# A change to a kernel

A Trainium2 kernel in raw Bass. Each change is traced through the code before it is run; then its result is given, and at the end why.

## The kernel

This version passes the check below. Parts that the changes do not touch are left out, as marked.

~~~python
from contextlib import ExitStack
import math
import concourse.bass as bass
from concourse import mybir
F32 = mybir.dt.float32
F32R = mybir.dt.float32r
I32 = mybir.dt.int32
U32 = mybir.dt.uint32
ALU = mybir.AluOpType
ACT = mybir.ActivationFunctionType
AX_X = mybir.AxisListType.X
P = 128
BANK = 512
MAGIC = 12582912.0
LN2_HI, LN2_LO = 0.693145751953125, 1.42860682030941723e-6
TWO_PI = (6.28125, 0.0019350051879882812, 3.0199157663446e-07)
BIG = 3.0e38
def resid_stack_kernel(nc, x, lengths, languages, labels, codebook, log_dt, C_ri, log_A_real, A_imag, D_skip,
                       W1, Wr, A_lang, B_lang, W2, A_lab, B_lab, W3, scale_log, A3_lora, B3_lora, out):
    B, H, L = x.shape
    N = A_imag.shape[1]
    NC = L // P
    E, R, _ = A_lang.shape
    ER = E * R
    NL, _, RL = A_lab.shape
    LR = NL * RL
    R3 = A3_lora.shape[0]
    K_CODES = codebook.shape[0]
    HB = 2
    TILES = H // HB
    SPAN = 32
    LOWC = ER + E + LR
    C_H, C_LOG, C_LOW = L, L + ER, L + ER + E
    MW = L + LOWC
    EW = L + ER
    KP = 2 * P
    PARTS = P // SPAN
    MULT = SPAN + 2 * PARTS + 2
    assert (B, N, ER, LR, HB * B, L // SPAN) == (64, 64, 128, 160, P, SPAN)
    MT = EW // P
    kpad = nc.dram_tensor("kpad", [H, 2, KP], F32, kind="Internal").ap()
    cursor = [(nc.sbuf_base + 31) // 32 * 32]
    def place(name, shape, dt, at=None):
        off = cursor[0] if at is None else at
        size = 4 * math.prod(shape[1:])
        t = nc.alloc_sbuf_tensor_at(name, shape, dt, offset=off)
        cursor[0] = off + (size + 31) // 32 * 32
        return t
    QUARTERS = 4
    QO = L // QUARTERS
    QT_TILES = QO // P
    QCOLS = QT_TILES * L
    ident = place("ident", [P, P], F32)
    iota = place("iota", [P, K_CODES], F32)
# ... lines 55 to 65 left out
    region_carry = cursor[0]
# ... lines 67 to 73 left out
    cursor[0] = after_lowrank
    Bw3 = place("Bw3", [P, NC, 3 * RL], F32)
    A3 = [place("A3a", [P, NC, QO], F32)]
    region_q = cursor[0]
# ... lines 78 to 82 left out
    cb = place("cb", [P, K_CODES], F32)
# ... lines 84 to 89 left out
    scale3 = place("scale3", [P, NC, NC], F32)
    inv_scale3 = place("inv_scale3", [P, NC, NC], F32)
    assert cursor[0] <= nc.sbuf_usable_end, cursor[0]
    E1 = place("E1", [P, NC, EW], F32, at=region_m)
    A2 = place("A2", [P, NC, L], F32)
    LA = place("LA", [P, NC, NL, RL], F32)
    W2s = place("W2s", [P, 2, L], F32)
    B3s = place("B3s", [2 * R3, L], F32R)
    A3hh = place("A3hh", [2 * R3, L], F32R)
    A3lo = place("A3lo", [2 * R3, L], F32R)
    assert cursor[0] <= region_carry, (cursor[0], region_carry)
# ... lines 101 to 107 stand in the diff
    C_U, C_W, C_CHUNK = slice(SPAN, SPAN + PARTS), slice(SPAN + PARTS, SPAN + 2 * PARTS), SPAN + 2 * PARTS
    theta = place("theta", [P, H, MULT], F32, at=region_q)
    turns = place("turns", [P, H, MULT], F32)
    rem = place("rem", [P, H, MULT], F32)
# ... lines 112 to 116 left out
    assert cursor[0] <= region_q + 4 * (5 * QCOLS + 2 * 1024)
    Kh = place("Kh", [H, P], F32R)
    Kl = place("Kl", [H, P], F32R)
    assert cursor[0] <= region_q + 4 * (5 * QCOLS + 2 * 1024)
# ... lines 121 to 133 stand in the diff
    len_i = place("len_i", [P, B], I32)
    len_f = place("len_f", [P, B], F32)
    ids_i = place("ids_i", [P, 2], I32)
    ids_f = place("ids_f", [P, 2], F32)
# ... lines 138 to 141 left out
    codesT = place("codesT", [K_CODES, 3, P], F32)
    sel = place("sel", [K_CODES, K_CODES], F32)
    assert cursor[0] <= region_carry + 4 * NC * EW
    CB = NC * B
    SB = CB - B
# ... lines 147 to 150 left out
    QB = place("QB", [P, HB, PARTS, SPAN], F32, at=at_quant3)
# ... lines 152 to 167 left out
    SL_ROWS = NC // HB
# ... lines 169 to 176 left out
    low3 = place("low3", [P, 3, RL], F32)
    lowTs = place("lowTs", [3 * RL, P], F32R)
    assert cursor[0] <= region_lowrank + 4 * NC * QO, (cursor[0], region_lowrank)
    with ExitStack() as ctx:
        bank = [ctx.enter_context(nc.psum_tensor(f"bank{n}", [P, BANK], F32)) for n in range(8)]
# ... lines 182 to 195 stand in the diff
        kf_ready, kh_ready, kl_ready = sem("kf_ready"), sem("kh_ready"), sem("kl_ready")
        b3_hi, b3_lo = sem("b3_hi"), sem("b3_lo")
        quant_init, quant_done, v_used = sem("quant_init"), sem("quant_done"), sem("v_used")
        qt_full, qt_free, a3_ready = sem("qt_full"), sem("qt_free"), sem("a3_ready")
        m_full, m_taken, m_lo, lowrank_hi, lowrank_lo = sem("m_full"), sem("m_taken"), sem("m_lo"), sem("lowrank_hi"), sem("lowrank_lo")
        passed = {e: sem(f"waits_passed_{e}") for e in ("dve", "pool")}
        def hold(eng, name):
# ... lines 203 to 221 stand in the diff
        M_LAST = mno["m", LAST_Q, 0]
        def m_bank(n):
            return bank[2 + n % 6 if n < M_LAST else 4 + n % 4]
        def m_before(n):
            return max([k + 1 for k in range(n) if m_bank(k) is m_bank(n)], default=0)
        def stage(j):
            return bank[jobno[j] % 2]
        def m_parts(q, mt):
            cols = slice(q * QO, (q + 1) * QO)
# ... lines 231 to 244 left out
        def load_toep(i):
            for k in range(PARTS):
                src = bass.AP(kpad.tensor, HB * i * 2 * KP + P - SPAN * k - SPAN + 1, [[1, SPAN], [KP, 2 * HB], [1, P]])
# ... lines 248 to 265 left out
        with nc.Block() as block:
            @block.sync
            def _(sp):
# ... lines 269 to 272 left out
                def load_q(i):
                    sp.wait_ge(xq_done, HB * i)
                    load_x(i, X, x_loaded)
                def load_T(i):
                    sp.wait_ge(xT_done, HB * i)
                    load_x(i, XT, xt_loaded)
# ... lines 279 to 311 stand in the diff
                sp.wait_ge(consts_ready, 1)
                sp.dma_start(kpad[:, :, 0:P], zpad[:, :, :]).then_inc(kpad_stored, 16)
                sp.dma_start(Drow[:, :], D_skip.rearrange("(a h) -> a h", a=1)).then_inc(ld_d, 16)
                for it in range(NC):
                    sp.dma_start(LA[:, it, :, :], A_lab[:, it * P:(it + 1) * P, :].rearrange("l i r -> i l r")).then_inc(ld_la, 16)
# ... lines 317 to 354 left out
            def _(pool):
# ... lines 356 to 386 left out
                def step(ins):
                    n_step[0] += 1
                    ins.then_inc(pool_step, 1)
                    pool.wait_ge(pool_step, n_step[0])
# ... lines 391 to 398 left out
                pool.affine_select(out=ident[:, :], in_=ident[:, :], compare_op=ALU.not_equal, fill=1.0, base=0,
                                   pattern=[[-1, P]], channel_multiplier=1).then_inc(consts_ready, 1)
                pool.wait_ge(consts_ready, 1)
                def finish_quarter(q):
                    for t in range(QT_TILES):
                        pool.wait_ge(v_used, QT_TILES * q + t + 1)
# ... lines 405 to 430 stand in the diff
                    if j == ("lap", MT - 1):
                        pool.wait_ge(lowrank_hi, 3)
                        pool.tensor_tensor(Ml[:, :, C_H:C_LOW], AT[:, :, :], Mh[:, :, C_H:C_LOW].bitcast(F32), ALU.subtract).then_inc(lowrank_lo, 1)
                        pool.tensor_tensor(Ml[:, :, C_LOW:MW], LAp[:, 0:NC, :], Mh[:, :, C_LOW:MW].bitcast(F32), ALU.subtract).then_inc(lowrank_lo, 1)
                        pool.tensor_tensor(BLl[:, :], LAp[:, NC, :], BLh[:, :].bitcast(F32), ALU.subtract).then_inc(lowrank_lo, 1)
# ... lines 436 to 441 left out
                    elif name == "m":
                        q, mt = which
                        n = mno[j]
                        pool.wait_ge(m_taken, n + 1)
                        rows, hi, lo = m_parts(q, mt)
                        if mt == MT:
                            rows = slice(2 * RL, 3 * RL)
                            lo = hi = hi[2 * RL:3 * RL, :]
                            pool.wait_ge(m_lo, n)
                            pool.wait_ge(a3_ready, QT_TILES * min(q + 2, QUARTERS))
# ... lines 452 to 458 stand in the diff
                            expand_b(0, first=True)
                            pool.wait_ge(qb_step, Q_STEPS)
                        elif j == ("m", LAST_Q, 4):
                            pool.wait_ge(tab_out, 1)
                            expand_c(None, Q_STEPS)
# ... lines 464 to 481 left out
            def _(pe):
                def state_transpose(i, first=False):
# ... lines 484 to 486 left out
                    for hh in range(HB):
                        last = pe.transpose(psZ[0][:, hh * P:(hh + 1) * P], QB[:, hh, :, :].rearrange("p k r -> p (k r)"), ident[:, :])
                    last.then_inc(bT_done, 1)
                def chunk_states(i, hh, first=False):
# ... lines 491 to 495 left out
                    for n, (w, p) in enumerate(PARTS3):
                        last = pe.matmul(psZ[hh][:, 0:SB].rearrange("p (c b) -> p c b", b=B), (Bh, Bl)[w][:, hh, :],
# ... lines 498 to 535 left out
                def low_gated(i):
                    pe.wait_ge(hgTl_done, i + 1)
                    for n, (a, b) in enumerate(((hgTh, BLh), (hgTh, BLl), (hgTl, BLh))):
                        last = pe.matmul(psL[:, ER + E:LOWC], a[:, :], b[:, :], start=False, stop=(n == 2), skip_group_check=True)
# ... lines 540 to 547 left out
                def low_out(i):
                    pe.wait_ge(lowTl_done, i + 1)
                    for nh in range(2):
                        last = pe.matmul(psO[nh][:, :], lowTs[:, :], R2s[:, nh * BANK:(nh + 1) * BANK], start=False, stop=True)
# ... lines 552 to 575 left out
                pe.wait_ge(consts_ready, 1)
                def several(j, count, one):
                    if jobno[j] >= 2:
                        pe.wait_ge(stage_free, jobno[j] - 1)
                    for n in range(count):
                        last = one(stage(j), n)
# ... lines 582 to 590 stand in the diff
                        pe.wait_ge(b3_lo, 2)
                        pe.wait_ge(a3_pad, 1)
                    o = (q * QT_TILES + t) * P
                    cols = slice(half * BANK, (half + 1) * BANK)
                    factors = ((B3s[:, o:o + P], A3hh[:, cols]), (B3s[:, o:o + P], A3lo[:, cols]))
                    several(("delta", q, n), 2, lambda ps, m: pe.matmul(ps[:, :], *factors[m], start=(m == 0), stop=(m == 1)))
                def w2t(ot, half):
# ... lines 598 to 601 left out
                def codes_t():
                    pe.wait_ge(places_ready, 1)
                    src = (cbw[:, 3, :], tau[:, 0:K_CODES], cb[:, :])
                    several(("codesT",), 3, lambda ps, n: pe.transpose(ps[0:K_CODES, n * P:(n + 1) * P], src[n], ident[:, :]))
                def codes():
# ... lines 607 to 609 left out
                def nat4_t():
                    pe.wait_ge(nat4_ready, 1)
                    several(("nat4",), 4, lambda ps, n: pe.transpose(ps[:, n * H:(n + 1) * H], nat4[:, n, :], ident[0:H, 0:H]))
                def at(g):
                    if g == 0:
                        pe.wait_ge(ld_rank, 48)
                    several(("at", g), 4, lambda ps, n: pe.transpose(
# ... lines 617 to 632 stand in the diff
                                             start=(it == 0), stop=(it == NC - 1))
                    last.then_inc(qt_full, 1)
                def lap(mt):
                    if mt == 0:
                        pe.wait_ge(ld_la, 16 * NC)
# ... lines 638 to 640 left out
                def a3(q, n):
# ... lines 642 to 645 left out
                def kern():
# ... lines 647 to 649 left out
                    for h in range(H):
                        last = pe.matmul(bank[2][0:SPAN, PARTS * h:PARTS * (h + 1)], Vt[:, h, :], X1T[:, h, 0:PARTS], start=True, stop=True)
                    last.then_inc(kern_full, 1)
                def kern_transpose():
                    pe.wait_ge(kf_ready, 1)
                    for k in range(PARTS):
                        last = pe.transpose(bank[3][0:H, k * SPAN:(k + 1) * SPAN], Kt[:, k, :], ident[0:SPAN, 0:SPAN])
                    last.then_inc(kernT_full, 1)
                def m(q, mt):
                    n = mno[("m", q, mt)]
                    if mt == 0:
                        pe.wait_ge(stage_free, jobno[("a3", q, 3)] + 1)
                        pe.wait_ge(a3_ready, QT_TILES * (q + 1))
                        if q == 0:
                            pe.wait_ge(qt_free, NC)
                            pe.wait_ge(bw_ready, 3)
                    if m_before(n):
                        pe.wait_ge(m_taken, m_before(n))
                    rows = 3 * RL if mt == MT else P
                    for kt in range(NC):
# ... lines 670 to 676 stand in the diff
                    do[name](*which)
                    if j == ("m", LAST_Q, 4):
                        state_transpose(0, first=True)
                    elif j == ("m", LAST_Q, 5):
# ... lines 681 to 703 left out
            def _(act):
                def x_hi(i, hh, first=False):
# ... lines 706 to 708 left out
                    cols = slice(hh * B, (hh + 1) * B)
# ... lines 710 to 785 left out
                def step(ins):
                    n_step[0] += 1
                    ins.then_inc(act_step, 1)
                    act.wait_ge(act_step, n_step[0])
                def take(j, out, in_, scale=1.0):
                    act.wait_ge(stage_full, jobno[j] + 1)
                    act.activation(out, in_, ACT.Copy, scale=scale).then_inc(stage_free, 1)
                def sines(k):
                    act.wait_ge(tab_rem, k + 1)
                    rows = slice(k * HH, (k + 1) * HH)
# ... lines 796 to 802 left out
                def state_columns():
# ... lines 804 to 808 left out
                    for hh, rows in enumerate((lo_n, hi_n)):
                        for n, (t, scale) in enumerate(((pow_r, 1.0), (pow_i, 1.0), (pow_i, -1.0))):
                            last = act.activation(coef[rows, :, :, n], t[rows, hh:H:HB, C_CHUNK:MULT], ACT.Copy, scale=scale)
                    last.then_inc(cols_ready, 1)
                def kernel_rows():
# ... lines 814 to 819 stand in the diff
                    step(act.activation(nat[:, 4, :], nat[:, 3, :], ACT.Sin, scale=0.5))
                    step(act.activation(nat[:, 5, :], nat[:, 3, :], ACT.Abs))
                    act.activation(nat[:, 6, :], nat[:, 5, :], ACT.Sin, bias=half_pi[0:H, 0:1], scale=-0.5).then_inc(nat_sin, 1)
                def init_quarter(q):
                    act.activation(qq[q][:, :, :].rearrange("p t k -> p (t k)"), cb[:, 0:1].to_broadcast([P, QCOLS]), ACT.Copy).then_inc(quant_init, 1)
# ... lines 825 to 849 stand in the diff
                        take(j, tabs[:, :, :], stage(j)[:, 0:4 * H].rearrange("p (q h) -> p q h", q=4))
                    elif name == "at":
                        g = which[0]
                        take(j, AT[:, 4 * g:4 * g + 4, 0:ER], stage(j)[:, :].rearrange("p (c e) -> p c e", c=4))
                    elif name == "wrt":
                        take(j, AT[:, :, ER:ER + E], stage(j)[:, 0:NC * E].rearrange("p (c e) -> p c e", c=NC))
                    elif name == "qt":
                        kt = which[0]
                        if kt == 2:
                            act.wait_ge(bw_ready, 3)
                            act.wait_ge(kpad_stored, 16)
                            act.wait_ge(early_done, 1)
                        s = 2 + 3 * (kt % 2)
                        act.wait_ge(qt_full, kt + 1)
# ... lines 864 to 871 stand in the diff
                        if mt == MT - 1:
                            act.wait_ge(stage_free, jobno[j] + 1)
                            act.activation(Mh[:, :, C_H:C_LOW], AT[:, :, :], ACT.Copy).then_inc(lowrank_hi, 1)
                            act.activation(Mh[:, :, C_LOW:MW], LAp[:, 0:NC, :], ACT.Copy).then_inc(lowrank_hi, 1)
                            act.activation(BLh[:, :], LAp[:, NC, :], ACT.Copy).then_inc(lowrank_hi, 1)
# ... lines 877 to 881 left out
                    else:
                        q, mt = which
                        n = mno[j]
                        rows, hi, _ = m_parts(q, mt)
                        act.wait_ge(m_full, n + 1)
                        act.activation(hi, m_bank(n)[rows, 0:QO], ACT.Copy)
                        if n == 0:
                            act.wait_ge(lowrank_lo, 3)
# ... lines 890 to 898 stand in the diff
                        elif j == ("m", LAST_Q, 3):
                            for hh in range(HB):
                                x_hi(0, hh, first=True)
# ... lines 902 to 932 left out
            def _(dve):
# ... lines 934 to 958 left out
                LEVELS = ((0, ODD, BEFORE_ODD), (1, slice(3, 4), slice(1, 2)), (1, slice(5, 6), slice(3, 4)), (0, EVEN, BEFORE_EVEN))
# ... lines 960 to 992 left out
                    def step(ins):
                        done[0] += 1
                        ins.then_inc(gate_step, 1)
                        dve.wait_ge(gate_step, GATE_STEPS * i + done[0])
# ... lines 997 to 1074 left out
                def step(ins):
                    n_step[0] += 1
                    ins.then_inc(dve_step, 1)
                    dve.wait_ge(dve_step, n_step[0])
                def exp_to(dst, src, rows, w):
                    t = [ex[0:rows, n, 0:w] for n in range(6)]
                    bits = ex_bits[0:rows, 0:w]
                    step(dve.tensor_scalar(t[0], src, -87.0, 88.0, ALU.max, ALU.min))
                    step(dve.tensor_scalar(t[1], t[0], 1.0 / math.log(2.0), MAGIC, ALU.mult, ALU.add))
                    step(dve.tensor_scalar(t[2], t[1], MAGIC, None, ALU.subtract))
                    step(dve.scalar_tensor_tensor(t[3], t[2], -LN2_HI, t[0], ALU.mult, ALU.add))
                    step(dve.scalar_tensor_tensor(t[4], t[2], -LN2_LO, t[3], ALU.mult, ALU.add))
                    step(dve.tensor_scalar(t[5], t[4], 1.0 / math.factorial(7), None, ALU.mult))
                    for n in range(6, 0, -1):
                        step(dve.scalar_tensor_tensor(t[5], t[5], 1.0 / math.factorial(n), t[4], ALU.add, ALU.mult))
                    step(dve.tensor_scalar(t[5], t[5], 1.0, None, ALU.add))
                    step(dve.tensor_scalar(bits, t[2], 127.0, float(1 << 23), ALU.add, ALU.mult))
                    step(dve.tensor_tensor(dst, t[5], bits.bitcast(F32), ALU.mult))
                def reduce_angle(dst, ang, tmp):
                    step(dve.tensor_scalar(tmp, ang, 1.0 / (2 * math.pi), MAGIC, ALU.mult, ALU.add))
                    step(dve.tensor_scalar(tmp, tmp, MAGIC, None, ALU.subtract))
                    step(dve.scalar_tensor_tensor(dst, tmp, -TWO_PI[0], ang, ALU.mult, ALU.add))
                    step(dve.scalar_tensor_tensor(dst, tmp, -TWO_PI[1], dst, ALU.mult, ALU.add))
                    return dve.scalar_tensor_tensor(dst, tmp, -TWO_PI[2], dst, ALU.mult, ALU.add)
# ... lines 1099 to 1126 left out
                dve.tensor_scalar(places, places, 1.0, None, ALU.subtract).then_inc(places_ready, 1)
                for n, (lo_part, raw, hi_part) in enumerate(((B3s[R3:2 * R3, :], B3raw[R3:2 * R3, :], B3s[R3:2 * R3, :]),
                                                             (A3lo[0:R3, :], A3raw[0:R3, :], A3hh[0:R3, :]))):
                    dve.wait_ge(b3_hi, n + 1)
                    dve.tensor_tensor(lo_part, raw, hi_part.bitcast(F32), ALU.subtract).then_inc(b3_lo, 1)
# ... lines 1132 to 1191 stand in the diff
                step(dve.tensor_copy(held[:, 0:1], cb[:, 0:1]))
                step(dve.tensor_copy(held[:, 1:K_CODES], kept_code[:, 0:K_CODES - 1]))
                step(dve.tensor_tensor(kept_code, kept_code, held, ALU.subtract))
                rise = kept_code
                n_kept = dve.value_load(n_steps[0:1, 0:1], min_val=0, max_val=K_CODES - 1)
                CH = step_t.shape[2]
# ... lines 1198 to 1200 left out
                def rise_from(k, at, vf, qf, first):
# ... lines 1202 to 1208 left out
                    for c in range(n_ch):
                        cols = slice(c * CH, (c + 1) * CH)
                        dve.wait_ge(dve_step, at + c + 1)
                        dve.tensor_tensor(qf[:, cols], qf[:, cols], step_t[:, c, :], ALU.add).then_inc(dve_step, 1)
                per = 2 * n_ch
                groups = QT_TILES * NC
                for q in range(QUARTERS):
                    tiles = slice(q * QT_TILES, (q + 1) * QT_TILES)
                    vf, df, qf = (t[:, :, :].rearrange("p t k -> p (t k)") for t in (vq, dq[q % 2], qq[q]))
# ... lines 1218 to 1223 stand in the diff
                        step(dve.tensor_tensor(vq[:, t, :], vq[:, t, :], dq[q % 2][:, t, :], ALU.add))
                    step(dve.tensor_tensor(vg, vg, inv_g, ALU.mult))
                    dve.wait_ge(quant_init, q + 1)
                    base = n_step[0]
# ... lines 1228 to 1255 left out
                def angles(half):
                    rows = slice(half * HH, (half + 1) * HH)
# ... lines 1258 to 1343 left out
    shape = inputs["x"].shape
# ... lines 1345 to 1348 left out
~~~

## The check

Each version is built for the chip and then run in the instruction-level simulator with its race detector on. The run must end, and the outputs must be finite and agree with the reference within bounds. A version can fail by a data race, a semaphore race, a deadlock, NaN or inf, wrong values, a read of memory that it has not written, or a refusal by the build. The simulator fills memory that was never written with NaN and refuses most reads of bytes that still belong to an earlier tile. The race detector takes semaphore waits and drains, with what follows from them, as order. Queue order serves between TensorE's matmuls and transposes, except in the row-tile case below; on another engine it does not order a compute instruction's write after an earlier compute instruction's read, whatever the distance. It also counts as data races, when nothing orders them, two engines on one PSUM bank and 32-partition quadrant, reads included; two matmuls from different row tiles of one tiling mode into one bank and quadrant; and two Pool instructions in which different Q7 cores both read or both write the same 16 partitions, the cores being counted from each operand's start partition. A wait on an engine's compute instruction covers its earlier compute instructions. Most reads of SBUF or PSUM bytes last written under another tensor's name are refused, padding included.

## Change 1, to the kernel above

~~~diff
--- before.py
+++ after.py
@@ -101,7 +101,9 @@
     A3.append(place("A3b", [P, NC, QO], F32, at=region_lowrank))
     m32 = place("m32", [P, 2, QO], F32)
     assert cursor[0] <= after_lowrank
-    B3n = place("B3n", [P, NC, 2, R3], F32, at=region_q + 4 * (5 * QCOLS + 2 * 1024))
+    B3n = place("B3n", [P, NC, R3], F32, at=region_q + 4 * (5 * QCOLS + 2 * 1024))
+    nat = place("nat", [H, 16, N], F32)
+    assert cursor[0] <= region_q + 4 * (6 * QCOLS + 2 * 1024)
     B3raw = place("B3raw", [2 * R3, L], F32, at=region_q + 4 * (6 * QCOLS + 2 * 1024))
     A3raw = place("A3raw", [2 * R3, L], F32)
     HH = H // 2
@@ -121,13 +123,15 @@
     at_turns, at_expo = region_q + 4 * H * MULT, region_q + 12 * H * MULT
     toep = place("toep", [P, HB, 2, P], F32R, at=at_turns)
     Vt = place("Vt", [P, H, SPAN], F32, at=region_q - 4 * NC * QO)
-    nat = place("nat", [H, 16, N], F32, at=region_carry + 4 * 2 * EW)
-    logs = place("logs", [H, 1 + N], F32)
+    logs = place("logs", [H, 1 + N], F32, at=region_q + 4 * (6 * QCOLS + 2 * 1024))
     exps = place("exps", [H, 1 + N], F32)
     c_in = place("c_in", [H, N, 2], F32)
     nat4 = place("nat4", [H, 4, 2 * N], F32)
-    ex = place("ex", [P, 6, H + 1], F32)
-    ex_bits = place("ex_bits", [P, H + 1], I32)
+    nx = place("nx", [H, 7, 1 + N], F32)
+    nx_bits = place("nx_bits", [H, 1 + N], I32)
+    assert cursor[0] <= region_q + 4 * (7 * QCOLS + 2 * 1024)
+    ex = place("ex", [P, 6, NC * NC], F32, at=region_carry + 4 * 2 * EW)
+    ex_bits = place("ex_bits", [P, NC * NC], I32)
     A_nat = place("A_nat", [P, L], F32)
     Wr_nat = place("Wr_nat", [E, L], F32)
     BwIn = place("BwIn", [P, NC, RL], F32)
@@ -182,14 +186,15 @@
         def sem(name):
             return ctx.enter_context(nc.semaphore(name))
         ld_kgen, ld_codes, ld_ids, ld_d = sem("ld_kgen"), sem("ld_codes"), sem("ld_ids"), sem("ld_d")
-        ld_b3, ld_rank, ld_w1, ld_blang, ld_la = sem("ld_b3"), sem("ld_rank"), sem("ld_w1"), sem("ld_blang"), sem("ld_la")
+        ld_b3, ld_a3, ld_rank, ld_blang, ld_la = sem("ld_b3"), sem("ld_a3"), sem("ld_rank"), sem("ld_blang"), sem("ld_la")
+        ld_w1 = [sem(f"ld_w1_block{it}") for it in range(NC)]
         ld_w2, ld_w3 = [sem("ld_w2a"), sem("ld_w2b")], [sem(f"ld_w3_tile{t}") for t in range(QT_TILES)]
         kpad_stored = sem("kpad_stored")
         consts_ready, pool_step, bw_ready, e1_ready, a2_ready = (
             sem("consts_ready"), sem("pool_step"), sem("bw_ready"), sem("e1_ready"), sem("a2_ready"))
         dve_step, act_step, stage_full, stage_free = sem("dve_step"), sem("act_step"), sem("stage_full"), sem("stage_free")
         places_ready, sel_ready, early_done = sem("places_ready"), sem("sel_ready"), sem("early_done")
-        nat_rem, nat_sin, nat4_ready = sem("nat_rem"), sem("nat_sin"), sem("nat4_ready")
+        nat_rem, nat_sin, nat_den, nat_inv, nat4_ready = sem("nat_rem"), sem("nat_sin"), sem("nat_den"), sem("nat_inv"), sem("nat4_ready")
         tab_rem, tab_sin, tab_pow, tab_out = sem("tab_rem"), sem("tab_sin"), sem("tab_pow"), sem("tab_out")
         exp_ready, exp_done, cols_ready, a3_pad = sem("exp_ready"), sem("exp_done"), sem("cols_ready"), sem("a3_pad")
         kern_full, kern_taken, kernT_full = sem("kern_full"), sem("kern_taken"), sem("kernT_full")
@@ -203,19 +208,19 @@
             eng.sem_inc(passed[name], 1)
         def deltas(q):
             return [("delta", q, n) for n in range(2 * QT_TILES)]
-        order = [("b3t", 0), ("b3t", 1), ("codesT",)] + deltas(0) + [("w2t", 0, 0), ("w2t", 0, 1)]
-        between = {0: [("codes",)], 1: [("nat4",), ("at", 0), ("at", 1), ("wrt",)], 2: deltas(1), 5: deltas(2), NC - 1: deltas(3)}
+        order = [("b3t", 0), ("b3t", 1), ("w2t", 0, 0), ("w2t", 0, 1), ("qt0", 0), ("codesT",)] + deltas(0) + [("qt0", 1), ("codes",)]
+        between = {1: [("at", 0), ("at", 1), ("wrt",)], 2: deltas(1), 4: [("nat4",)], 5: deltas(2)}
         for kt in range(NC):
             if kt + 1 < NC:
                 order += [("w2t", kt + 1, 0), ("w2t", kt + 1, 1)]
             order += [("qt", kt)] + between.get(kt, [])
-        order += [("a3", 0, n) for n in range(4)] + [("lap", mt) for mt in range(MT)]
+        order += [("a3", 0, n) for n in range(4)] + [("lap", mt) for mt in range(MT)] + deltas(3)
         for q in range(QUARTERS):
             for mt in range(MT + 1):
                 order += [("m", q, mt)]
-                if q + 1 < QUARTERS and mt in (2, 4, 6, 8):
-                    order += [("a3", q + 1, mt // 2 - 1)]
-        jobs = [j for j in order if j[0] not in ("qt", "m")]
+                if q + 1 < QUARTERS and mt in (3, 5, 7, 8):
+                    order += [("a3", q + 1, (3, 5, 7, 8).index(mt))]
+        jobs = [j for j in order if j[0] not in ("qt0", "qt", "m")]
         jobno = {j: n for n, j in enumerate(jobs)}
         mno = {j: n for n, j in enumerate(j for j in order if j[0] == "m")}
         LAST_Q = QUARTERS - 1
@@ -279,33 +284,33 @@
                 def load_within(i):
                     sp.wait_ge(t0_done, HB * i)
                     load_toep(i)
-                for n in range(2):
-                    sp.dma_start(B3n[:, :, n, :], B3_lora.rearrange("(t p) r -> p t r", p=P)).then_inc(ld_b3, 16)
-                    sp.dma_start(A3raw[n * R3:(n + 1) * R3, :], A3_lora).then_inc(ld_b3, 16)
-                sp.dma_start(cb[:, :], bass.AP(codebook.tensor, 0, [[0, P], [1, K_CODES]])).then_inc(ld_codes, 16)
-                sp.dma_start(scale3[:, :, :], scale_log.rearrange("(t p) g a -> p t (g a)", p=P)).then_inc(ld_codes, 16)
-                sp.dma_start(logs[:, 0:1], log_dt.rearrange("(h a) -> h a", a=1)).then_inc(ld_kgen, 16)
-                sp.dma_start(logs[:, 1:1 + N], log_A_real).then_inc(ld_kgen, 16)
-                sp.dma_start(nat[:, 0, :], A_imag).then_inc(ld_kgen, 16)
-                sp.dma_start(c_in[:, :, :], C_ri).then_inc(ld_kgen, 16)
-                for ot in range(NC):
-                    sp.dma_start(E1[:, ot, 0:L], W1[ot * P:(ot + 1) * P, :]).then_inc(ld_w1, 16)
                 def load_w2(ot):
                     sp.dma_start(W2s[:, ot % 2, :], W2[ot * P:(ot + 1) * P, :]).then_inc(ld_w2[ot % 2], 16)
                 def load_w3(q, t):
                     sp.dma_start(vq[:, t, :], W3[q * QO + t * P:q * QO + (t + 1) * P, :]).then_inc(ld_w3[t], 16)
+                sp.dma_start(B3n[:, :, :], B3_lora.rearrange("(p t) r -> p t r", t=NC)).then_inc(ld_b3, 16)
+                sp.dma_start(cb[:, :], bass.AP(codebook.tensor, 0, [[0, P], [1, K_CODES]])).then_inc(ld_codes, 16)
                 load_w2(0)
-                load_w2(1)
-                for it in range(NC):
-                    sp.dma_start(E1[:, it, L:EW].rearrange("p (e r) -> p e r", e=E),
-                                 B_lang[:, it * P:(it + 1) * P, :].rearrange("e o r -> o e r")).then_inc(ld_blang, 16)
+                for n in range(2):
+                    sp.dma_start(A3raw[n * R3:(n + 1) * R3, :], A3_lora).then_inc(ld_a3, 16)
+                sp.dma_start(scale3[:, :, :], scale_log.rearrange("(t p) g a -> p t (g a)", p=P)).then_inc(ld_codes, 16)
                 for t in range(QT_TILES):
                     load_w3(0, t)
+                load_w2(1)
                 sp.dma_start(len_i[:, :], bass.AP(lengths.tensor, 0, [[0, P], [1, B]])).then_inc(ld_ids, 16)
                 for hh in range(HB):
                     rows = slice(hh * B, (hh + 1) * B)
                     sp.dma_start(ids_i[rows, 0:1], languages.rearrange("(b a) -> b a", a=1)).then_inc(ld_ids, 16)
                     sp.dma_start(ids_i[rows, 1:2], labels.rearrange("(b a) -> b a", a=1)).then_inc(ld_ids, 16)
+                for it in range(NC):
+                    sp.dma_start(E1[:, it, L:EW].rearrange("p (e r) -> p e r", e=E),
+                                 B_lang[:, it * P:(it + 1) * P, :].rearrange("e o r -> o e r")).then_inc(ld_blang, 16)
+                sp.wait_ge(b3_lo, 2)
+                sp.wait_ge(a3_pad, 1)
+                sp.dma_start(logs[:, 0:1], log_dt.rearrange("(h a) -> h a", a=1)).then_inc(ld_kgen, 16)
+                sp.dma_start(logs[:, 1:1 + N], log_A_real).then_inc(ld_kgen, 16)
+                sp.dma_start(nat[:, 0, :], A_imag).then_inc(ld_kgen, 16)
+                sp.dma_start(c_in[:, :, :], C_ri).then_inc(ld_kgen, 16)
                 sp.dma_start(A_nat[:, :], A_lang.rearrange("e r d -> (e r) d")).then_inc(ld_rank, 16)
                 sp.dma_start(Wr_nat[:, :], Wr).then_inc(ld_rank, 16)
                 sp.dma_start(BwIn[:, :, :], B_lab.rearrange("(t p) r -> p t r", p=P)).then_inc(ld_rank, 16)
@@ -405,26 +410,121 @@
                         rounded = qq[q][:, t, :].rearrange("p (g k) -> p g k", g=NC)
                         step(pool.tensor_tensor(rounded, rounded, scale3[:, q * QT_TILES + t, :].unsqueeze(2).broadcast_to([P, NC, P]), ALU.mult))
                     pool.tensor_tensor(qq[q][:, :, :], qq[q][:, :, :], dq[q % 2][:, :, :], ALU.add).then_inc(quant_done, 1)
-                pool.wait_ge(ld_b3, 64)
-                pool.tensor_tensor(A3lo[R3:, :], A3raw[R3:, :], A3raw[R3:, :], ALU.subtract).then_inc(a3_pad, 1)
-                pool.wait_ge(a3_pad, 1)
-                pool.wait_ge(ld_w1, 16 * NC)
-                for it in range(NC):
+                def madd(out, a, scale, b):
+                    step(pool.tensor_scalar(nx[:, 6, 0:out.shape[1]], a, scale, None, ALU.mult))
+                    step(pool.tensor_tensor(out, nx[:, 6, 0:out.shape[1]], b, ALU.add))
+                def exp_to(dst, src, w):
+                    t = [nx[:, n, 0:w] for n in range(6)]
+                    bits = nx_bits[:, 0:w]
+                    step(pool.tensor_scalar(t[0], src, -87.0, 88.0, ALU.max, ALU.min))
+                    step(pool.tensor_scalar(t[1], t[0], 1.0 / math.log(2.0), MAGIC, ALU.mult, ALU.add))
+                    step(pool.tensor_scalar(t[2], t[1], MAGIC, None, ALU.subtract))
+                    madd(t[3], t[2], -LN2_HI, t[0])
+                    madd(t[4], t[2], -LN2_LO, t[3])
+                    step(pool.tensor_scalar(t[5], t[4], 1.0 / math.factorial(7), None, ALU.mult))
+                    for n in range(6, 0, -1):
+                        step(pool.tensor_scalar(t[5], t[5], 1.0 / math.factorial(n), None, ALU.add))
+                        step(pool.tensor_tensor(t[5], t[5], t[4], ALU.mult))
+                    step(pool.tensor_scalar(t[5], t[5], 1.0, None, ALU.add))
+                    step(pool.tensor_scalar(bits, t[2], 127.0, float(1 << 23), ALU.add, ALU.mult))
+                    step(pool.tensor_tensor(dst, t[5], bits.bitcast(F32), ALU.mult))
+                dt, eA, Aim = exps[:, 0:1], exps[:, 1:1 + N], nat[:, 0, :]
+                dtA_re, dtA_im = nat[:, 1, :], nat[:, 2, :]
+                Er, Ei, Cr, Ci = nat[:, 9, :], nat[:, 10, :], c_in[:, :, 0], c_in[:, :, 1]
+                num_r, num_i, t0, t1, den = (nat[:, k, :] for k in (11, 12, 13, 14, 15))
+                inv = nat[:, 7, :]
+                def nat_angles():
+                    pool.wait_ge(ld_kgen, 64)
+                    exp_to(exps[:, :], logs[:, :], 1 + N)
+                    step(pool.tensor_scalar(dtA_re, eA, dt, -1.0, ALU.mult, ALU.mult))
+                    step(pool.tensor_scalar(dtA_im, Aim, dt, None, ALU.mult))
+                    rem_n, turn_n = nat[:, 3, :], nat[:, 7, :]
+                    step(pool.tensor_scalar(turn_n, dtA_im, 1.0 / (2 * math.pi), MAGIC, ALU.mult, ALU.add))
+                    step(pool.tensor_scalar(turn_n, turn_n, MAGIC, None, ALU.subtract))
+                    madd(rem_n, turn_n, -TWO_PI[0], dtA_im)
+                    madd(rem_n, turn_n, -TWO_PI[1], rem_n)
+                    step(pool.tensor_scalar(turn_n, turn_n, -TWO_PI[2], None, ALU.mult))
+                    pool.tensor_tensor(rem_n, rem_n, turn_n, ALU.add).then_inc(nat_rem, 1)
+                    pool.wait_ge(nat_rem, 1)
+                def nat_step():
+                    sh, ch, mag = nat[:, 4, :], nat[:, 6, :], nat[:, 8, :]
+                    exp_to(mag, dtA_re, N)
+                    pool.wait_ge(nat_sin, 1)
+                    step(pool.tensor_tensor(Er, sh, sh, ALU.mult))
+                    step(pool.tensor_scalar(Er, Er, -2.0, 1.0, ALU.mult, ALU.add))
+                    step(pool.tensor_tensor(Er, Er, mag, ALU.mult))
+                    step(pool.tensor_scalar(Er, Er, 1.0, None, ALU.subtract))
+                    step(pool.tensor_tensor(Ei, sh, ch, ALU.mult))
+                    step(pool.tensor_scalar(Ei, Ei, 2.0, None, ALU.mult))
+                    step(pool.tensor_tensor(Ei, Ei, mag, ALU.mult))
+                def nat_products():
+                    step(pool.tensor_tensor(t0, Cr, Er, ALU.mult))
+                    step(pool.tensor_tensor(t1, Ci, Ei, ALU.mult))
+                    step(pool.tensor_tensor(num_r, t0, t1, ALU.subtract))
+                    step(pool.tensor_tensor(t0, Cr, Ei, ALU.mult))
+                    step(pool.tensor_tensor(t1, Ci, Er, ALU.mult))
+                    step(pool.tensor_tensor(num_i, t0, t1, ALU.add))
+                    step(pool.tensor_tensor(t0, eA, eA, ALU.mult))
+                    step(pool.tensor_tensor(t1, Aim, Aim, ALU.mult))
+                    pool.tensor_tensor(den, t0, t1, ALU.add).then_inc(nat_den, 1)
+                def nat_columns():
+                    lo_n, hi_n = slice(0, N), slice(N, 2 * N)
+                    pool.wait_ge(nat_inv, 1)
+                    for s in range(2):
+                        cols = slice(s * N, (s + 1) * N)
+                        step(pool.tensor_copy(nat4[:, 0, cols], dtA_re))
+                        step(pool.tensor_copy(nat4[:, 1, cols], dtA_im))
+                    step(pool.tensor_tensor(t0, num_i, Aim, ALU.mult))
+                    step(pool.tensor_tensor(t1, num_r, eA, ALU.mult))
+                    step(pool.tensor_tensor(t0, t0, t1, ALU.subtract))
+                    step(pool.tensor_scalar(t0, t0, 2.0, None, ALU.mult))
+                    step(pool.tensor_tensor(t0, t0, inv, ALU.mult))
+                    step(pool.tensor_copy(nat4[:, 2, lo_n], t0))
+                    step(pool.tensor_scalar(nat4[:, 3, hi_n], t0, -1.0, None, ALU.mult))
+                    step(pool.tensor_tensor(t0, num_r, Aim, ALU.mult))
+                    step(pool.tensor_tensor(t1, num_i, eA, ALU.mult))
+                    step(pool.tensor_tensor(t0, t0, t1, ALU.add))
+                    step(pool.tensor_scalar(t0, t0, 2.0, None, ALU.mult))
+                    step(pool.tensor_tensor(t0, t0, inv, ALU.mult))
+                    step(pool.tensor_copy(nat4[:, 3, lo_n], t0))
+                    pool.tensor_copy(nat4[:, 2, hi_n], t0).then_inc(nat4_ready, 1)
+                    pool.wait_ge(nat4_ready, 1)
+                def e1_diagonal(it):
+                    pool.wait_ge(ld_w1[it], 16)
                     d = E1[:, it, it * P:(it + 1) * P]
                     pool.tensor_tensor(d, d, ident[:, :], ALU.add).then_inc(e1_ready, 1)
-                for it in range(NC):
+                def a2_diagonal(it):
                     pool.wait_ge(stage_free, jobno[("w2t", it, it // 4)] + 1)
                     d = A2[:, it, it * P:(it + 1) * P]
                     pool.tensor_tensor(d, d, ident[:, :], ALU.add).then_inc(a2_ready, 1)
-                    if it == 0:
-                        pool.wait_ge(ld_blang, 16 * NC)
-                        pool.tensor_scalar(E1[:, :, L:EW], E1[:, :, L:EW], 2.0, None, ALU.mult).then_inc(e1_ready, 1)
-                    if it == 1:
-                        pool.wait_ge(ld_rank, 48)
-                        for n in range(3):
-                            pool.tensor_scalar(Bw3[:, :, n * RL:(n + 1) * RL], BwIn[:, :, :], 0.5, None, ALU.mult).then_inc(bw_ready, 1)
-                    if it == NC - 3:
-                        finish_quarter(0)
+                e1_diagonal(0)
+                e1_diagonal(1)
+                pool.wait_ge(ld_a3, 32)
+                pool.tensor_tensor(A3lo[R3:, :], A3raw[R3:, :], A3raw[R3:, :], ALU.subtract).then_inc(a3_pad, 1)
+                pool.wait_ge(a3_pad, 1)
+                a2_diagonal(0)
+                for it in range(2, NC):
+                    e1_diagonal(it)
+                pool.wait_ge(ld_blang, 16 * NC)
+                pool.tensor_scalar(E1[:, :, L:EW], E1[:, :, L:EW], 2.0, None, ALU.mult).then_inc(e1_ready, 1)
+                a2_diagonal(1)
+                pool.wait_ge(e1_ready, NC + 1)
+                nat_angles()
+                a2_diagonal(2)
+                pool.wait_ge(ld_rank, 48)
+                for n in range(3):
+                    pool.tensor_scalar(Bw3[:, :, n * RL:(n + 1) * RL], BwIn[:, :, :], 0.5, None, ALU.mult).then_inc(bw_ready, 1)
+                pool.wait_ge(bw_ready, 3)
+                nat_step()
+                a2_diagonal(3)
+                nat_products()
+                pool.wait_ge(nat_den, 1)
+                a2_diagonal(4)
+                nat_columns()
+                a2_diagonal(5)
+                finish_quarter(0)
+                a2_diagonal(6)
+                a2_diagonal(7)
                 finish_quarter(1)
                 for j in order:
                     name, *which = j
@@ -452,7 +552,7 @@
                         pool.tensor_tensor(lo, m32[rows, n % 2, :], hi.bitcast(F32), ALU.subtract).then_inc(m_lo, 1)
                         if mt == MT:
                             pool.wait_ge(m_lo, n + 1)
-                        if j == ("m", 0, 4):
+                        if j == ("m", 0, 8):
                             finish_quarter(2)
                         if j == ("m", LAST_Q, 2):
                             pool.wait_ge(cols_ready, 1)
@@ -582,9 +682,9 @@
                     last.then_inc(stage_full, 1)
                 def b3t(g):
                     if g == 0:
-                        pe.wait_ge(ld_b3, 64)
+                        pe.wait_ge(ld_b3, 16)
                     several(("b3t", g), 4, lambda ps, n: pe.transpose(
-                        ps[0:2 * R3, n * P:(n + 1) * P], B3n[:, 4 * g + n, :, :].rearrange("p n r -> p (n r)"), ident[:, :]))
+                        ps[0:R3, n * P:(n + 1) * P], B3n[:, 4 * g + n, :], ident[:, :]))
                 def delta(q, n):
                     t, half = n // 2, n % 2
                     if q == 0 and n == 0:
@@ -617,16 +717,24 @@
                         ps[:, n * P:(n + 1) * P], A_nat[:, (4 * g + n) * P:(4 * g + n + 1) * P], ident[:, :]))
                 def wrt():
                     several(("wrt",), NC, lambda ps, c: pe.transpose(ps[:, c * E:(c + 1) * E], Wr_nat[:, c * P:(c + 1) * P], ident[0:E, 0:E]))
+                def qt0(part):
+                    if part == 0:
+                        pe.wait_ge(a2_ready, 1)
+                        pe.wait_ge(stage_free, jobno[("w2t", 0, 1)] + 1)
+                    for it in range(part * NC // 2, (part + 1) * NC // 2):
+                        pe.wait_ge(e1_ready, it + 1)
+                        for n in range(2):
+                            pe.matmul(bank[2 + n][:, :], A2[:, it, 0:P], E1[:, it, n * BANK:(n + 1) * BANK], start=(it == 0), stop=(it == NC - 1))
                 def qt(kt):
-                    if kt == 0:
-                        pe.wait_ge(e1_ready, NC)
                     pe.wait_ge(a2_ready, kt + 1)
                     pe.wait_ge(stage_free, jobno[("w2t", kt, 1)] + 1)
                     if kt >= 2:
                         pe.wait_ge(qt_free, kt - 1)
                     s = 2 + 3 * (kt % 2)
                     for n, (a, b) in enumerate(((0, BANK), (BANK, L), (L, EW))):
-                        if kt == 0 and a == L:
+                        if kt == 0 and a < L:
+                            continue
+                        if kt == 0:
                             pe.wait_ge(e1_ready, NC + 1)
                         for it in range(NC):
                             last = pe.matmul(bank[s + n][:, 0:b - a], A2[:, it, kt * P:(kt + 1) * P], E1[:, it, a:b],
@@ -670,7 +778,7 @@
                         lhs = Bw3[:, kt, :] if mt == MT else QT[:, kt, mt * P:(mt + 1) * P]
                         last = pe.matmul(m_bank(n)[0:rows, 0:QO], lhs, A3[q % 2][:, kt, :], start=(kt == 0), stop=(kt == NC - 1))
                     last.then_inc(m_full, 1)
-                do = dict(b3t=b3t, delta=delta, w2t=w2t, codesT=codes_t, codes=codes, nat4=nat4_t, at=at, wrt=wrt, qt=qt, lap=lap,
+                do = dict(b3t=b3t, delta=delta, w2t=w2t, codesT=codes_t, codes=codes, nat4=nat4_t, at=at, wrt=wrt, qt0=qt0, qt=qt, lap=lap,
                           a3=a3, m=m)
                 for j in order:
                     name, *which = j
@@ -814,6 +922,8 @@
                     act.activation(Vt[lo_n, :, :], pow_r[lo_n, :, 0:SPAN], ACT.Copy)
                     act.activation(Vt[hi_n, :, :], pow_i[hi_n, :, 0:SPAN], ACT.Copy).then_inc(cols_ready, 1)
                 lo_n, hi_n = slice(0, N), slice(N, 2 * N)
+                for it in range(NC):
+                    act.dma_start(E1[:, it, 0:L], W1[it * P:(it + 1) * P, :]).then_inc(ld_w1[it], 16)
                 def nat_sine():
                     act.wait_ge(nat_rem, 1)
                     act.wait_ge(consts_ready, 1)
@@ -825,25 +935,29 @@
                 for j in order:
                     name, *which = j
                     if name == "b3t":
-                        take(j, B3raw[:, which[0] * BANK:(which[0] + 1) * BANK], stage(j)[0:2 * R3, :], scale=0.5)
+                        blocks = slice(4 * which[0], 4 * which[0] + 4)
+                        act.wait_ge(stage_full, jobno[j] + 1)
+                        for rows in (slice(0, R3), slice(R3, 2 * R3)):
+                            last = act.activation(B3raw[rows, :].rearrange("r (p t) -> r t p", t=NC)[:, blocks, :],
+                                                  stage(j)[0:R3, :].rearrange("r (t p) -> r t p", t=4), ACT.Copy, scale=0.5)
+                        last.then_inc(stage_free, 1)
                         if which[0] == 1:
                             act.wait_ge(stage_free, jobno[j] + 1)
                             act.activation(B3s[:, :], B3raw[:, :], ACT.Copy).then_inc(b3_hi, 1)
-                            act.wait_ge(ld_b3, 64)
+                            act.wait_ge(ld_a3, 32)
                             act.activation(A3hh[:, :], A3raw[:, :], ACT.Copy).then_inc(b3_hi, 1)
                     elif name == "delta":
                         q, n = which
                         if n == 0 and q >= 2:
                             act.wait_ge(quant_done, q - 1)
                         take(j, dq[q % 2][:, n // 2, n % 2 * BANK:(n % 2 + 1) * BANK], stage(j)[:, :])
+                        if (q, n) == (0, 2 * QT_TILES - 1):
+                            init_quarter(0)
                     elif name == "w2t":
                         ot, half = which
                         take(j, A2[:, 4 * half:4 * half + 4, ot * P:(ot + 1) * P], stage(j)[:, :].rearrange("p (t k) -> p t k", t=4))
-                        if j == ("w2t", 1, 1):
-                            nat_sine()
                     elif name == "codesT":
                         take(j, codesT[:, :, :], stage(j)[0:K_CODES, 0:3 * P].rearrange("p (n k) -> p n k", n=3))
-                        init_quarter(0)
                     elif name == "codes":
                         take(j, steps[:, :, :], stage(j)[:, 0:2 * K_CODES].rearrange("p (n k) -> p n k", n=2))
                     elif name == "nat4":
@@ -864,8 +978,12 @@
                         act.activation(QT[:, kt, 0:BANK], bank[s][:, :], ACT.Copy)
                         act.activation(QT[:, kt, BANK:L], bank[s + 1][:, :], ACT.Copy)
                         act.activation(QT[:, kt, L:EW], bank[s + 2][:, 0:ER], ACT.Copy).then_inc(qt_free, 1)
-                        if kt in (3, 4, 6):
-                            init_quarter((3, 4, 6).index(kt) + 1)
+                        if kt == 1:
+                            nat_sine()
+                        elif kt in (3, 5, 7):
+                            init_quarter(kt // 2)
+                    elif name == "qt0":
+                        pass
                     elif name == "lap":
                         mt = which[0]
                         take(j, LAp[:, mt, :], stage(j)[:, 0:LR])
@@ -890,9 +1008,9 @@
                         if n >= 2:
                             act.wait_ge(m_lo, n - 1)
                         act.activation(m32[rows, n % 2, :], m_bank(n)[rows, 0:QO], ACT.Copy).then_inc(m_taken, 1)
-                        if j == ("m", 2, 4):
+                        if j == ("m", 2, 5):
                             sines(0)
-                        elif j == ("m", 2, 6):
+                        elif j == ("m", 2, 7):
                             exponentials()
                         elif j == ("m", LAST_Q, 2):
                             state_columns()
@@ -1132,60 +1250,15 @@
                 flat = scale3[:, :, :].rearrange("p t g -> p (t g)")
                 exp_to(flat, flat, P, NC * NC)
                 step(dve.reciprocal(inv_scale3[:, :, :], scale3[:, :, :]))
-                dve.wait_ge(ld_kgen, 64)
-                exp_to(exps[:, :], logs[:, :], H, 1 + N)
-                dt, eA, Aim = exps[:, 0:1], exps[:, 1:1 + N], nat[:, 0, :]
-                step(dve.tensor_scalar(nat[:, 1, :], eA, dt, -1.0, ALU.mult, ALU.mult))
-                step(dve.tensor_scalar(nat[:, 2, :], Aim, dt, None, ALU.mult))
-                dtA_re, dtA_im = nat[:, 1, :], nat[:, 2, :]
-                reduce_angle(nat[:, 3, :], dtA_im, nat[:, 7, :]).then_inc(nat_rem, 1)
-                exp_to(nat[:, 8, :], dtA_re, H, N)
-                dve.wait_ge(stage_free, jobno[("codesT",)] + 1)
-                dve.wait_ge(consts_ready, 1)
-                dve.tensor_scalar(sel[:, :], iota[0:K_CODES, :], codesT[:, 0, 0:1], None, ALU.is_equal).then_inc(sel_ready, 1)
-                dve.wait_ge(nat_sin, 1)
-                sh, ch, mag = nat[:, 4, :], nat[:, 6, :], nat[:, 8, :]
-                step(dve.scalar_tensor_tensor(nat[:, 9, :], sh, -2.0, sh, ALU.mult, ALU.mult))
-                step(dve.scalar_tensor_tensor(nat[:, 9, :], nat[:, 9, :], 1.0, mag, ALU.add, ALU.mult))
-                step(dve.tensor_scalar(nat[:, 9, :], nat[:, 9, :], 1.0, None, ALU.subtract))
-                step(dve.scalar_tensor_tensor(nat[:, 10, :], sh, 2.0, ch, ALU.mult, ALU.mult))
-                step(dve.tensor_tensor(nat[:, 10, :], nat[:, 10, :], mag, ALU.mult))
-                Er, Ei, Cr, Ci = nat[:, 9, :], nat[:, 10, :], c_in[:, :, 0], c_in[:, :, 1]
-                num_r, num_i, t0, t1, t2 = (nat[:, k, :] for k in (11, 12, 13, 14, 15))
-                step(dve.tensor_tensor(t0, Cr, Er, ALU.mult))
-                step(dve.tensor_tensor(t1, Ci, Ei, ALU.mult))
-                step(dve.tensor_tensor(num_r, t0, t1, ALU.subtract))
-                step(dve.tensor_tensor(t0, Cr, Ei, ALU.mult))
-                step(dve.tensor_tensor(t1, Ci, Er, ALU.mult))
-                step(dve.tensor_tensor(num_i, t0, t1, ALU.add))
-                step(dve.tensor_tensor(t0, eA, eA, ALU.mult))
-                step(dve.tensor_tensor(t1, Aim, Aim, ALU.mult))
-                step(dve.tensor_tensor(t0, t0, t1, ALU.add))
-                step(dve.reciprocal(t2, t0))
-                step(dve.tensor_tensor(t0, num_i, Aim, ALU.mult))
-                step(dve.tensor_tensor(t1, num_r, eA, ALU.mult))
-                step(dve.tensor_tensor(t0, t0, t1, ALU.subtract))
-                lo_n, hi_n = slice(0, N), slice(N, 2 * N)
-                step(dve.scalar_tensor_tensor(nat4[:, 2, lo_n], t0, 2.0, t2, ALU.mult, ALU.mult))
-                step(dve.scalar_tensor_tensor(nat4[:, 3, hi_n], t0, -2.0, t2, ALU.mult, ALU.mult))
-                step(dve.tensor_tensor(t0, num_r, Aim, ALU.mult))
-                step(dve.tensor_tensor(t1, num_i, eA, ALU.mult))
-                step(dve.tensor_tensor(t0, t0, t1, ALU.add))
-                step(dve.scalar_tensor_tensor(nat4[:, 3, lo_n], t0, 2.0, t2, ALU.mult, ALU.mult))
-                step(dve.scalar_tensor_tensor(nat4[:, 2, hi_n], t0, 2.0, t2, ALU.mult, ALU.mult))
-                for s in range(2):
-                    cols = slice(s * N, (s + 1) * N)
-                    step(dve.tensor_copy(nat4[:, 0, cols], dtA_re))
-                    last = dve.tensor_copy(nat4[:, 1, cols], dtA_im)
-                    if s == 0:
-                        step(last)
-                last.then_inc(nat4_ready, 1)
                 dve.wait_ge(ld_ids, 80)
                 step(dve.tensor_copy(len_f[:, :], len_i[:, :]))
                 step(dve.tensor_tensor(mask[:, :, :], lidx[:, :, :], len_f[:, :].unsqueeze(1).broadcast_to([P, NC, B]), ALU.is_lt))
                 step(dve.tensor_copy(ids_f[:, :], ids_i[:, :]))
                 step(dve.tensor_scalar(langbias[:, :], iota[:, 0:E], ids_f[:, 0:1], 5.0, ALU.is_equal, ALU.mult))
                 dve.tensor_scalar(labsel[:, :], iota[:, 0:NL], ids_f[:, 1:2], None, ALU.is_equal).then_inc(early_done, 1)
+                dve.wait_ge(stage_free, jobno[("codesT",)] + 1)
+                dve.wait_ge(consts_ready, 1)
+                dve.tensor_scalar(sel[:, :], iota[0:K_CODES, :], codesT[:, 0, 0:1], None, ALU.is_equal).then_inc(sel_ready, 1)
                 dve.wait_ge(stage_free, jobno[("codes",)] + 1)
                 kept_tau, kept_code = steps[:, 0, :], steps[:, 1, :]
                 held = step_t[:, 0, 0:K_CODES]
@@ -1218,6 +1291,9 @@
                     vg, qg = (t[:, :, :].rearrange("p t (g k) -> p (t g) k", g=NC) for t in (vq, qq[q]))
                     inv_g, scale_g = (t[:, tiles, :].rearrange("p t g -> p (t g)").unsqueeze(2).broadcast_to([P, groups, P])
                                       for t in (inv_scale3, scale3))
+                    if q == 1:
+                        dve.wait_ge(nat_den, 1)
+                        dve.reciprocal(nat[:, 7, :], nat[:, 15, :]).then_inc(nat_inv, 1)
                     dve.wait_ge(stage_free, jobno[("delta", q, 2 * QT_TILES - 1)] + 1)
                     for t in range(QT_TILES):
                         dve.wait_ge(ld_w3[t], 16 * (q + 1))
~~~

### Trace

1. Hunks in order.
- Placement: `B3n` becomes [P, NC, R3]. `nat` goes behind it. `logs`, `exps`, `c_in`, `nat4`, `nx`, `nx_bits` go to `region_q + 4*(6*QCOLS+2048)`, the address of `B3raw`. `ex` moves to `region_carry + 8*EW`.
- Semaphores: new `ld_a3`, `ld_w1[0..7]`, `nat_den`, `nat_inv`.
- `order`: new `qt0`; `codes` earlier; `nat4` after `qt 4`; `deltas(3)` after `lap`; `a3` at mt 3, 5, 7, 8.
- SP: loads reordered; the `ld_kgen` loads wait on `b3_lo`, `a3_pad`.
- Pool: takes the `nat` arithmetic; `finish_quarter(2)` at `("m",0,8)`.
- PE: `b3t` on R3 rows; `qt0` into banks 2, 3.
- ACT: W1 loads; `b3t` copy in two halves; `init_quarter`, `nat_sine`, `sines`, `exponentials` moved.
- DVE: loses the `nat` block; `sel` later; a reciprocal at `q == 1`.

2. Sizes. L=1024, NC=8, EW=1152, MT=9, QO=256, QT_TILES=2, QCOLS=2048 (8192 bytes). `KP = 2*P` and `Kh [H, P]` bound H by 128; R3 is not printed. `nat` takes 16*64*4 = 4096 bytes and `B3n` 32*R3 bytes, at most 2048, so the first assert holds. The second group: logs 288, exps 288, c_in 512, nat4 2048, nx 1824, nx_bits 288 = 5248, under 8192.

3. Aliasing of `logs`..`nx_bits` over `B3raw` (4096 bytes) and the first 1152 bytes of `A3raw`. Who reads the old tensors? ACT copies both, with `b3_hi` 1 and 2. DVE subtracts after `b3_hi`, raising `b3_lo` to 2. Pool reads `A3raw[R3:]` for `a3_pad`. SP has `wait_ge(b3_lo, 2)` and `wait_ge(a3_pad, 1)` before the four loads. Pool writes `exps`, `nx`, `nat4` after `ld_kgen >= 64`. All readers are ordered before the new writes.

4. `nat[:, 0, :]` load against `B3n`. `nat` lies behind `B3n`, without overlap. Formerly unnamed bytes there belong to buffers whose placement (lines 78 to 82) is left out; slot 5 of the region is one of `qq`/`dq`, examined in step 8.

5. `b3t` copy. The second activation reads `stage(j)[0:R3]` in PSUM and writes `B3raw[R3:2*R3]`, a shift of partitions between input and output. The Trainium skill does not say whether ScalarE allows it. The two halves write disjoint rows; `stage_free` on the last covers the first. The index `(p t)` gives row p*8+t; the output view `r (p t) -> r t p` puts block t, partition p at column p*8+t. Values agree. The `B3s` copy waits `stage_free >= jobno+1`.

6. Job numbers: b3t 0,1; w2t(0,·) 2,3; codesT 4; delta0 5-8; codes 9; w2t1 10,11; w2t2 12,13; at 14,15; wrt 16; w2t3 17,18; delta1 19-22; w2t4 23,24; w2t5 25,26; nat4 27; w2t6 28,29; delta2 30-33; w2t7 34,35; a3(0) 36-39; lap 40-48; delta3 49-52.

7. Is there a cycle early on? `qt0(0)` needs `a2_ready >= 1` and `e1_ready` up to 4. Pool: e1 0, 1, `a3_pad`, `a2_diagonal(0)` (job 2), e1 2..7. No job after 3 is needed. The increments are in order on Pool, so `e1_ready >= it+1` names diagonal `it`. `A2[:, it, 0:P]` comes from jobs 2, 3. The group in banks 2, 3 stays open while jobs use banks 0, 1 only; `qt(0)` raises `qt_full` after bank 4, later in the PE queue. That closes.
`nat_sine` runs after ACT's `qt 1`, needing `nat_rem`; Pool's `nat_angles` follows `a2_diagonal(1)` (job 10). `qt 2` needs `a2_diagonal(2)`, right after, waiting for job 12, taken before `qt 1`. `nat_step` waits `nat_sin`, then `a2_diagonal(3)` (job 17), `nat_products`, `a2_diagonal(4)` (job 24). No cycle so far.

8. `nat_inv`. DVE at `q == 1` waits `nat_den`, and has finished quarter 0, which needed job 8 and `quant_init >= 1`. `nat_columns` then runs, `nat4_ready` frees job 27, after `qt 4`, which needs `a2_diagonal(4)`, issued before. `qt 5` needs `a2_diagonal(5)` (job 26). `finish_quarter(0)` waits `v_used` and raises `quant_done` to 1, which ACT needs at job 30. DVE quarter 1 needs `quant_init >= 2`, given after `qt 3`. All satisfiable.
`init_quarter(2)` at `qt 5` and `(3)` at `qt 7` write `qq[2]`, `qq[3]`. If slot 5 is one of them it overwrites `nat`, and slot 6 overwrites `nat4`. By `qt 5` ACT has taken job 27, which follows `nat4_ready`, which follows `nat_inv`, `nat_sin` and all Pool steps. `B3n` was read at jobs 0, 1. Ordered. The placement of those slots is left out.

9. `deltas(3)`. ACT waits `quant_done >= 2` at job 49. Pool runs `finish_quarter(1)` before its loop; it needs `v_used` 3, 4 from DVE quarter 1. This precedes `("lap", 8)`. PE `m(0,0)` waits `stage_free >= 40`. `finish_quarter(2)` at `("m",0,8)` precedes `a3(2,0)` at `m(1,3)`. `("m",0,9)` waits `a3_ready >= 4`; `a3(1,3)` is issued after mt 8. Closed. The SP waits for later W3 loads are left out.

10. Pool legality and order. `tensor_scalar` and `tensor_tensor` on SBUF only, no PSUM operand. `max`/`min` and the I32 output `bits` on Pool: the Trainium skill does not say. Each stepped instruction waits on itself. All `nat` operands start at partition 0, so one core serves each 16 partitions.
Unstepped neighbours: `e1_diagonal(0)`, `(1)` both read `ident` with the same cores. Then `A3lo[R3:]`, `A3raw[R3:]` start at partition R3, so core 0 touches partitions R3 upward. The preceding instructions touch `E1` and `ident`, other bytes, and `pool.wait_ge(a3_pad, 1)` separates the following ones. The previous two diagonals are unordered against it, but share no tensor.
`a2_diagonal` followed by `nat` work: different tensors. `E1[:, :, L:EW]` is disjoint from the diagonals. `nat_products` ends with `den` unstepped, then `wait_ge(nat_den, 1)` before `t0` is rewritten. `nat[:, 7]`: `turn_n` read ends at `nat_rem`, before DVE's write. ACT reads `nat[:, 3]`, writes 4..6; `nat_step` writes 8 meanwhile.

11. Values. `Er = (1 - 2sh²)·mag - 1`, as before. `Ei = 2·sh·ch·mag`. The Horner step `(t5 + c)·t4` is unchanged. `madd` uses `nx[:, 6]`, outside t0..t5. `nat4` columns keep their signs.

12. DVE neighbours. `ex` width 64 fits `NC*NC`. Removed waits: `ld_kgen`, `nat_sin` go with their data. `consts_ready` now comes after the reads of `iota` for `langbias`; `iota` is written by Pool in left-out lines. `sel` follows `early_done` unstepped, reading `iota` only. PE `codes` needs `sel_ready`, which needs job 4 and `ld_ids`; no cycle. The reciprocal is unstepped but on separate bytes. ACT's `init_quarter(0)` reads `cb`, ordered through `codesT`.

13. Weighing. No printed line shows a certain fault. The riskiest new access is the loading of `logs`/`c_in` over `B3raw`, closed by `sp.wait_ge(b3_lo, 2)` and `sp.wait_ge(a3_pad, 1)`. Possible faults, in order: a build refusal of the Pool ops or the shifted ACT copy; a race on `iota` or on reused bytes in left-out lines. The forecast is a pass, with moderate confidence.

Verdict before the run: it passes the check (chance of passing: 57 in 100).

### Result

The version failed with a data race.

~~~text
RaceCondition: Serialization hazard (Pool instruction with Q7 core 4 reading SBUF partitions 64-79 then Pool instruction with Q7 core 0 reading SBUF partitions 64-79): the earlier instruction is Pool instruction #17 and engine Pool is only synchronized with Pool instructions through #15 when the current instruction issues; two Q7 cores both reading, or both writing, the same 16 SBUF partitions at the same time can corrupt data and hang the Pool engine (seen on trn2 hardware). Make the Pool engine wait for the earlier instruction's completion before it issues the current one.
Earlier instruction:
I-1077 :  PL TensorTensor wait:S[ld_w1_block1]>=16 out=[dt.float32@E1_84_set+1280:[[9216, 128], [1, 128]]] in=[dt.float32@E1_84_set+1280:[[9216, 128], [1, 128]], dt.float32@ident_49_set:[[128, 128], [1, 128]]] op=AluOpType.add  update:S[e1_ready]++1
Current instruction:
I-1079 :  PL TensorTensor wait:S[ld_a3]>=32 out=[dt.float32r@A3lo_90_set+65536:[[1024, 64], [1, 1024]]] in=[dt.float32@A3raw_96_set+65536:[[1024, 64], [1, 1024]], dt.float32@A3raw_96_set+65536:[[1024, 64], [1, 1024]]] op=AluOpType.subtract  update:S[a3_pad]++1
~~~

## Trying a fix

The message pairs I-1077, the second diagonal add (`ld_w1_block1`, 128 partitions from 0), with I-1079, the `a3_pad` subtract, whose operands start at partition 64. Cores count from each operand's start, so partitions 64-79 belong to core 4 in the first and core 0 in the second. Pool is synchronized only through #15; I-1077 is #17. Change 1 put `e1_diagonal(0)` and `e1_diagonal(1)` before the subtract without a wait. Pool must wait for `e1_ready` 2, which also covers the first diagonal. The same slip threatens `("m", 0, 9)`: its rows start at `2 * RL`, and `finish_quarter(2)` now ends just before it, later than `m_lo` 9. Whether `a3_ready` covers that end rests on unprinted lines, so a wait on `quant_done` 3 belongs there.

~~~diff
--- before.py
+++ after.py
@@ -500,4 +500,5 @@
                 e1_diagonal(0)
                 e1_diagonal(1)
+                pool.wait_ge(e1_ready, 2)
                 pool.wait_ge(ld_a3, 32)
                 pool.tensor_tensor(A3lo[R3:, :], A3raw[R3:, :], A3raw[R3:, :], ALU.subtract).then_inc(a3_pad, 1)
@@ -555,4 +556,5 @@
                         if j == ("m", 0, 8):
                             finish_quarter(2)
+                            pool.wait_ge(quant_done, 3)
                         if j == ("m", LAST_Q, 2):
                             pool.wait_ge(cols_ready, 1)
~~~

Both waits name increments that Pool has already issued, so neither can deadlock: two diagonals give `e1_ready` 2, and the third finished quarter gives `quant_done` 3, assuming quarters finish in order. Later increments of `e1_ready` follow its wait. The subtract then starts after both diagonals, and `a3_pad` guards what follows. The remaining risk is a hidden fault: DVE now reads `iota` for `langbias` before its printed `consts_ready` wait, and reused bytes depend on unprinted placements. Chance of passing: 66 in 100.

The patched version passed the check.

The run confirms that the patched order passes the check; the patched version was not run on a chip. `pool.wait_ge(e1_ready, 2)` cures the reported pair and gives up the overlap of the two diagonals with the subtract. `pool.wait_ge(quant_done, 3)` is a precaution: no run tested it alone, so the need for it is not proven, and it rests on unprinted `a3_ready` increments, as the try says. The late `consts_ready` wait raised no failure.

## Why change 1 failed

The deciding rule comes from the check: two Pool instructions, when nothing orders them, may not have different cores both reading, or both writing, the same 16 partitions, whatever the tensors. In the passing kernel the subtract came before the diagonals, between `pool.wait_ge(consts_ready, 1)` and `pool.wait_ge(a3_pad, 1)`.

The message reports corruption and hangs seen on trn2. The Trainium skill's GPSIMD Engine Reference agrees that consecutive Pool instructions are no barrier between cores.

The trace in hindsight. Step 10 reached the pair and dismissed it. It noted that "core 0 touches partitions R3 upward", then closed with "The previous two diagonals are unordered against it, but share no tensor." It assumed that a race needs common bytes, although the check's printed rule names only cores and partitions, reads included. The same step closes "`a2_diagonal` followed by `nat` work: different tensors" with the same insufficient reason, but its conclusion agrees with the printed rule: `A2`, `ident` and the `nat` operands all start at partition 0, so each partition has the same core in both. The patched version passed with no wait added there.

Steps 9 and 10 did not examine `finish_quarter(2)` against `("m", 0, 9)`, whose subtract reads `m32` from partition 2 * RL. The printed wait on `a3_ready` may or may not cover the quarter's last add, since its increments are left out; no run shows that pair failing.

Step 13 ranked the loads over `B3raw` as the riskiest access. Its other suspicions, the Pool ops and the shifted ACT copy, and the later `consts_ready` wait of step 12, stand unchanged in the patched version and raise no failure there. Step 12 says that `sel` reads `iota` only, which is false: it also reads `codesT[:, 0, 0:1]`, and the wait on `stage_free` for the `codesT` job orders that read. Step 2 names `KP = 2*P` as a bound on H, but of the two lines only `Kh [H, P]` gives one. The byte sums of steps 2 and 3 and the job numbers of step 6 recount correctly.

To carry over. When Pool instructions are reordered, compare the start partitions of the operands of each pair that has no completion wait between them. Where the starts differ and the partitions overlap, so that different cores read, or write, the same partitions, the checker wants Pool to wait for the completion of the earlier instruction, or of a later Pool instruction issued before the current one, or an explicit drain between the two, even for two reads of different tensors.
